# A change to a kernel

A Trainium2 kernel in raw Bass. Each change is traced through the code before it is run; then its result is given, and at the end why.

## The inputs

The reference program's inputs, by name, type and shape:

~~~text
x: float32 [8, 128, 256]
ctx_2048: float32 [8, 128, 256]
L0_attn_ln_w: float32 [256]
L0_attn_ln_b: float32 [256]
L0_attn_in_proj_w: float32 [1288, 256]
L0_attn_dt_bias: float32 [8]
L0_attn_A_log: float32 [8]
L0_attn_Dp: float32 [8]
L0_attn_norm_w: float32 [512]
L0_attn_out_proj_w: float32 [256, 512]
L0_attn_fc1_w: float32 [1024, 256]
L0_attn_fc1_b: float32 [1024]
L0_attn_fc2_w: float32 [256, 1024]
L0_attn_fc2_b: float32 [256]
L0_xattn_wq: float32 [256, 2048]
L0_xattn_wk: float32 [256, 512]
L0_xattn_wv: float32 [256, 512]
L0_xattn_wo: float32 [2048, 256]
L0_xattn_wk_ctx: float32 [256, 512]
L0_xattn_wv_ctx: float32 [256, 512]
L0_xattn_q_norm_w: float32 [128]
L0_xattn_k_norm_w: float32 [128]
L0_ffn_w_router: float32 [8, 256]
L0_ffn_wg: float32 [8, 640, 256]
L0_ffn_wu: float32 [8, 640, 256]
L0_ffn_wd: float32 [8, 256, 640]
L0_ffn_sg: float32 [2, 640, 256]
L0_ffn_su: float32 [2, 640, 256]
L0_ffn_sd: float32 [2, 256, 640]
~~~

## The kernel

This version passes the check below. Parts that the changes do not touch are left out, as marked.

~~~python
from contextlib import ExitStack
import numpy as np
import concourse.bass as bass
from concourse import mybir
ALU = mybir.AluOpType
ACT = mybir.ActivationFunctionType
AX_X = mybir.AxisListType.X
F32 = mybir.dt.float32
F32R = mybir.dt.float32r
U32 = mybir.dt.uint32
I32 = mybir.dt.int32
P = 128
# ... lines 13 to 22 left out
AH, KVH, AD = 16, 4, 128
AREP = AH // KVH
MT = 2
# ... lines 26 to 34 left out
def products(pe, out, lhs, rhs, first, last):
# ... lines 36 to 38 left out
    return pe.matmul(out, ll, rh, start=False, stop=last)
# ... lines 40 to 45 left out
def pool_wait(pool, sem, value, turn, step=1):
    if isinstance(value, int):
# ... lines 48 to 51 left out
def decoder_layer(nc, a, out):
    with ExitStack() as whole:
        dram = lambda name: a[name]
        def scope(ctx):
            sb = lambda name, shape, dt=F32, side=None: ctx.enter_context(nc.sbuf_tensor(name, shape, dt, side=side))
            ps = lambda name, shape: ctx.enter_context(nc.psum_tensor(name, shape, F32))
# ... lines 58 to 67 left out
        sb, ps, sem = scope(whole)
        ident = sb("ident", [P, P])
        x_tok = sb("x_tok", [P, BATCH, DM])
        acc = sb("acc", [P, BATCH, DM])
        s_const = sem("s_const")
        wr = sb("wr", [P, KT, E])
        rank = sb("rank", [P, E])
        s_router = sem("s_router")
        s_zero = sem("s_zero")
        xs = nc.dram_tensor("rows_in", (NBLK * BLK, DM), F32, kind="Internal").ap()
        ys = nc.dram_tensor("rows_out", (NBLK * BLK, DM), F32, kind="Internal").ap()
        with ExitStack() as both:
            weights = AttentionWeights(scope(both)[0])
            state_space_layer(nc, a, scope, ident, x_tok, acc, s_const, weights, wr, rank, s_router)
            cross_attention(nc, a, scope, ident, x_tok, weights, s_zero, xs)
        experts(nc, a, scope, ident, x_tok, acc, wr, rank, s_router, xs, ys, s_zero, out)
class AttentionWeights:
    def __init__(self, sb):
        self.sb = sb
    def place(self):
        sb = lambda name, shape, dt=F32: self.sb(name, shape, dt, side="right")
        self.wq_hi = sb("wq_hi", [P, KT, KVH, AREP * AD], F32R)
        self.wq_lo = sb("wq_lo", [P, KT, KVH, AREP * AD], F32R)
        self.wkv_hi = sb("wkv_hi", [P, 2 * KT, KVH, 2 * AD], F32R)
        self.wkv_lo = sb("wkv_lo", [P, 2 * KT, KVH, 2 * AD], F32R)
        self.cq = sb("cq", [P, AD])
# ... lines 94 to 100 stand in the diff
        self.c_cur = sb("c_cur", [P, DM])
def state_space_layer(nc, a, scope, ident, x_tok, acc, s_const, aw, wr, rank, s_router):
    with ExitStack() as layer:
        sb, ps, sem = scope(layer)
        h_hi = sb("h_hi", [P, KT, TOK], F32R)
        h_lo = sb("h_lo", [P, KT, TOK], F32R)
        win_hi = sb("win_hi", [P, KT, WIN], F32R)
        win_lo = sb("win_lo", [P, KT, WIN], F32R)
        dt = sb("dt", [P, BATCH, NH])
        dta = sb("dta", [P, BATCH, NH])
        wout = sb("wout", [P, PAIRS, DM])
        d_col = sb("d_col", [P, 2, PAIRS // 2])
        nw_col = sb("nw_col", [P, 2, PAIRS // 2])
        upper = sb("upper", [P, P])
        lower = sb("lower", [P, P])
        tri = sb("tri", [P, NH, P])
        s_wout = sem("s_wout")
        s_norm_w = sem("s_norm_w")
        with ExitStack() as part:
            sb, ps, sem = scope(part)
            win_raw = sb("win_raw", [P, KT, RAW])
            fc1_raw = sb("fc1_raw", [P, KT, INTER])
            fc2_raw = sb("fc2_raw", [P, IT1, DM])
# ... lines 124 to 183 left out
            sp = sem("sp")
# ... lines 185 to 210 left out
            with nc.Block() as block:
# ... lines 212 to 239 left out
                def _(act):
# ... lines 241 to 246 left out
                    def fc1_high(k):
                        act.wait_ge(s_fc1[k], 16)
                        act.activation(fc1_hi[:, k, :], fc1_raw[:, k, :], ACT.Copy).then_inc(fc1hi_ready, 1)
                    def fc2_high(k):
                        s = slice(4 * k, 4 * k + 4)
                        act.wait_ge(s_fc2, 16)
                        act.activation(fc2_hi[:, s, :], fc2_raw[:, s, :], ACT.Copy).then_inc(fc2hi_ready, 1)
                    def h_quarter(g):
                        act.wait_ge(s_ln, 32)
                        for k in range(KT):
                            act.wait_ge(hT_ready, 2 * g + k + 1)
                            act.activation(h_f[:, k, g * 256:(g + 1) * 256], bank[(2 * g + k) % 4][:, 0:256],
                                           ACT.Identity, bias=lnb[:, k:k + 1],
                                           scale=lnw[:, k:k + 1]).then_inc(hf_ready, 1)
# ... lines 261 to 276 left out
                    for n in range(NWIN):
                        raw, hi, lo = win_piece(n)
                        act.activation(hi, raw, ACT.Copy).then_inc(winhi_ready, 1)
# ... lines 280 to 284 left out
                    for th in range(2):
                        act.wait_ge(dtp_ready, th + 1)
                        act.activation(dt_row[:, th * HALF:(th + 1) * HALF], bank[th][0:NH, :], ACT.Identity,
# ... lines 288 to 290 left out
                    act.activation(sp_e[:, :, :], sp_abs[:, :, :], ACT.Exp, scale=-1.0).then_inc(spa, 1)
# ... lines 292 to 310 left out
                def _(dve):
# ... lines 312 to 318 left out
                    def scaled(half):
                        dve.wait_ge(rstd_ready, half + 1)
                        for b in range(4 * half, 4 * half + 4):
                            dve.tensor_scalar(xhat[:, b, :], x_tok[:, b, :], mv[:, b, 0:1], rstd[:, b:b + 1],
                                              ALU.subtract, ALU.mult).then_inc(xhat_ready, 1)
                    def fc1_low(k):
                        dve.wait_ge(fc1hi_ready, k + 1)
                        dve.tensor_tensor(fc1_lo[:, k, :], fc1_raw[:, k, :], fc1_hi[:, k, :].bitcast(F32),
                                          ALU.subtract).then_inc(fc1lo_ready, 1)
                    def fc2_low(k):
                        s = slice(4 * k, 4 * k + 4)
                        dve.wait_ge(fc2hi_ready, k + 1)
                        dve.tensor_tensor(fc2_lo[:, s, :], fc2_raw[:, s, :], fc2_hi[:, s, :].bitcast(F32),
                                          ALU.subtract).then_inc(fc2lo_ready, 1)
                    def win_low(n):
                        raw, hi, lo = win_piece(n)
                        dve.wait_ge(winhi_ready, n + 1)
                        dve.tensor_tensor(lo, raw, hi.bitcast(F32), ALU.subtract).then_inc(winlo_ready, 1)
                    def h_split(g):
# ... lines 338 to 341 left out
                        dve.tensor_tensor(h_lo[:, :, s], h_f[:, :, s], h_hi[:, :, s].bitcast(F32),
                                          ALU.subtract).then_inc(hlo_ready, 1)
# ... lines 344 to 349 left out
                    def hidden_split(th, i):
# ... lines 351 to 354 left out
                        dve.tensor_tensor(g_lo[:, i, :], g_f[:, i % 2, :], g_hi[:, i, :].bitcast(F32),
                                          ALU.subtract).then_inc(glo_ready, 1)
# ... lines 357 to 362 left out
                    def softplus():
# ... lines 364 to 372 left out
                        dve.scalar_tensor_tensor(sp_d[:, :, :], sp_u[:, :, :], -1.0, sp_e[:, :, :], ALU.add,
                                                 ALU.subtract).then_inc(sp, 1)
# ... lines 375 to 379 left out
                        dve.tensor_tensor(sp_s[:, :, :], sp_ln[:, :, :], sp_t[:, :, :], ALU.subtract).then_inc(sp, 1)
# ... lines 381 to 491 left out
        with ExitStack() as part:
# ... lines 493 to 514 left out
            aw.place()
# ... lines 516 to 518 left out
            cos, sin, qw, qwr, kw, kwr = [right(name, [P, AD]) for name in ("cos", "sin", "qw", "qwr", "kw", "kwr")]
# ... lines 520 to 527 left out
                     "m_sqs", "m_ss", "m_ve", "m_ry", "m_out", "m_pre", "m_st", "m_mv", "m_ve2", "m_r2", "m_x1",
                     "m_ti")
            (m_const, m_zp, m_cp, m_xp, m_tanh, m_sz, m_c, m_x, m_xt, m_xs, m_tri, m_seg, m_dec,
             m_decm, m_g, m_w, m_y, m_yd, m_yg, m_sq, m_sqs, m_ss, m_ve, m_ry, m_out, m_pre, m_st, m_mv, m_ve2,
             m_r2, m_x1, m_ti) = [sem(n) for n in names]
            w_q, w_kv, w_small, w_tab, w_hi, w_lo = [sem(n) for n in ("w_q", "w_kv", "w_small", "w_tab", "w_hi", "w_lo")]
            NPAIR = BATCH // 2
            def chunk(c, j):
                pick = lambda t: t[:, :, bass.ds(j, 1), :].rearrange("p k g n -> p k (g n)")
                if c == 0:
                    return pick(wq_raw), pick(aw.wq_hi), pick(aw.wq_lo)
                return pick(wkv_raw), pick(aw.wkv_hi), pick(aw.wkv_lo)
            def over_pairs(eng, step):
                for c in range(2):
                    step(0, c, True, False)
                with eng.Fori(1, NPAIR - 1) as j:
                    for c in range(2):
                        step(j, c, False, False)
                for c in range(2):
                    step(NPAIR - 1, c, False, True)
            with nc.Block() as block:
                @block.sync
                def _(sp):
# ... lines 551 to 556 stand in the diff
                    sp.dma_start(wq_raw[:, :, :, :].rearrange("p k g n -> p k (g n)"),
                                 a["wq"].rearrange("(k p) n -> p k n", p=P)).then_inc(w_q, 16)
                    sp.dma_start(wkv_raw[:, :, :, :].rearrange("p k g n -> p k (g n)"),
                                 a["wkv"].rearrange("s (k p) n -> p (s k) n", p=P)).then_inc(w_kv, 16)
                @block.gpsimd
                def _(pool):
                    def triangle(n):
                        pool.wait_ge(m_seg, n)
                        pool.tensor_tensor(tri[:, :, :], upper[:, None, :].broadcast_to([P, NH, P]),
                                           dta[:, bass.ds(n, 1), :].rearrange("p b h -> p (b h)")[:, :, None]
                                           .broadcast_to([P, NH, P]), ALU.mult).then_inc(m_tri, 1)
                    def mask_decays(n, turn):
                        pool_wait(pool, m_dec, n + 1, turn)
                        pool.affine_select(out=dec[:, :, :], in_=dec[:, :, :], pattern=[[0, NH], [1, P]],
                                           compare_op=ALU.is_ge, fill=0.0, base=0,
                                           channel_multiplier=-1).then_inc(m_decm, 1)
                    def norm_scale(n, turn):
                        pool_wait(pool, m_mv, n + 1, turn)
                        pool.tensor_scalar(ve2[:, :], mv2[:, 1:2], 1.0, LN_EPS, ALU.mult, ALU.add).then_inc(m_ve2, 1)
                        pool.wait_ge(m_ve2, n + 1)
                        pool.tensor_tensor(r2[:, :], ve2[:, :], mh[:, :], ALU.pow).then_inc(m_r2, 1)
                    def split_chunk(j, c):
                        raw, hi, lo = chunk(c, j)
                        pool.wait_ge(w_hi, j * 2 + (c + 1))
                        pool.tensor_tensor(lo, raw, hi.bitcast(F32), ALU.subtract).then_inc(w_lo, 1)
                    def step(j, c, first, last):
                        n = j * 2 + c
                        if last and c:
                            split_chunk(j, c)
                        if not (last and c):
                            mask_decays(n + 1, turn_dec)
                        if not last:
# ... lines 589 to 591 left out
                        if not (last and c):
# ... lines 593 to 603 left out
                    pool.tensor_scalar(aw.x_cur[:, :], x_tok[:, 0, :], 1.0, 0.0, ALU.mult, ALU.add).then_inc(w_lo, 1)
                    norm_scale(BATCH - 1, None)
                @block.scalar
                def _(act):
# ... lines 608 to 612 left out
                    def copies(j):
                        two = lambda b: b.rearrange("p (a t) -> p a t", a=2)
                        act.wait_ge(m_g, j * 2)
                        for q in range(2):
                            act.wait_ge(m_cp, j * 2 + (q + 1))
                            act.activation(c_t[:, 2 * q:2 * q + 2, :], two(bc[:, q, :]), ACT.Copy).then_inc(m_c, 1)
                        act.wait_ge(m_xp, j + 1)
                        act.wait_ge(m_yd, j * 2)
                        act.activation(bx_t[:, :, :], two(bx[:, :]), ACT.Copy).then_inc(m_x, 1)
                    def gates(j):
                        act.wait_ge(m_yg, j * 2)
                        for q in range(2):
                            act.wait_ge(m_zp, j * 2 + (q + 1))
                            act.activation(th_z[:, 2 * q:2 * q + 2, :], bz[:, q, :].rearrange("p (a t) -> p a t", a=2),
                                           ACT.Tanh, scale=0.5).then_inc(m_tanh, 1)
                    def step(j, c, first, last):
                        n = j * 2 + c
                        if not (last and c):
# ... lines 631 to 634 left out
                        act.activation(hi, raw, ACT.Copy).then_inc(w_hi, 1)
# ... lines 636 to 638 left out
                        if c and not last:
# ... lines 640 to 646 left out
                def _(dve):
# ... lines 648 to 678 left out
                    def norm(n):
                        dve.wait_ge(m_mv, n + 1)
                        dve.wait_ge(m_r2, n + 1)
                        dve.tensor_scalar(x_tok[:, bass.ds(n, 1), :], pre[:, None, :], mv2[:, 0:1], r2[:, 0:1],
                                          ALU.subtract, ALU.mult).then_inc(m_x1, 1)
                    def step(j, c, first, last):
# ... lines 685 to 696 left out
                        dve.wait_ge(m_sq, n)
                        dve.tensor_tensor(yg[:, :, :], yd[:, :, :], sz[:, :, tk], ALU.mult).then_inc(m_yg, 1)
                        if not (first and c == 0):
                            norm_stats(n - 1)
                        dve.wait_ge(m_sq, n + 1)
                        dve.wait_ge(m_ss, n)
                        dve.tensor_reduce(sqs[:, :], sq[:, :, :].rearrange("p i l -> p l i"), AX_X,
                                          ALU.add).then_inc(m_sqs, 1)
                        if not (last and c):
                            weights(n + 1)
                        if not (last and c):
                            keep_x(n + 1)
                        if not (first and c == 0):
                            norm(n - 1)
                        dve.wait_ge(m_ss, n + 1)
                        dve.wait_ge(m_ry, n)
                        dve.tensor_scalar(ve[:, :], b_ss[:, 0:1], 1.0 / D_IN, 4 * LN_EPS, ALU.mult,
                                          ALU.add).then_inc(m_ve, 1)
                        if c and not last:
                            gates(j + 1)
                    dve.wait_ge(m_const, 2)
                    dve.wait_ge(s_const, 16 * 6)
# ... lines 719 to 730 stand in the diff
                    norm_stats(BATCH - 1)
                    norm(BATCH - 1)
                @block.tensor
                def _(pe):
                    def project(j, dst, col, tiles):
                        tok = bass.ds(j * TW, TW)
                        for i in range(tiles):
                            w = slice(col + i * P, col + (i + 1) * P)
                            for k in range(KT):
                                mm = products(pe, dst[:, i * TW:(i + 1) * TW], (win_hi[:, k, w], win_lo[:, k, w]),
                                              (h_hi[:, k, tok], h_lo[:, k, tok]), k == 0, k == KT - 1)
                        return mm
                    def project_z(j):
                        pe.wait_ge(m_dec, j * 2 + 1)
                        for q in range(2):
                            project(j, bz[:, q, :], Z0 + 2 * q * P, 2).then_inc(m_zp, 1)
                    def project_cbx(j):
                        pe.wait_ge(m_w, j * 2)
                        for q in range(2):
                            project(j, bc[:, q, :], C0 + 2 * q * P, 2).then_inc(m_cp, 1)
                        pe.wait_ge(m_xs, j * 2)
                        project(j, bx[:, :], BX0, 2).then_inc(m_xp, 1)
# ... lines 753 to 775 left out
                    def step(j, c, first, last):
                        n = j * 2 + c
                        if c and not last:
# ... lines 779 to 792 left out
                        elif not last:
# ... lines 794 to 804 left out
                        if c and not last:
# ... lines 806 to 811 left out
def cross_attention(nc, a, scope, ident, x_tok, aw, s_zero, xs):
    NS = BATCH * KVH
    QW = AREP * AD
    MW = MT * P
    with ExitStack() as layer:
        sb, ps, sem = scope(layer)
# ... lines 818 to 821 left out
        with ExitStack() as part:
            sb, ps, sem = scope(part)
            x_cur, c_cur = aw.x_cur, aw.c_cur
# ... lines 825 to 827 left out
            kv_s = sb("kv_s", [P, 2, 2, 2, AD])
# ... lines 829 to 831 left out
            rs = sb("rs", [P, KVH, AREP + 2])
# ... lines 833 to 837 left out
            u3 = sb("u3", [P, AD])
            q_r = sb("q_r", [P, AREP, AD])
            k_r = sb("k_r", [P, 2, AD])
            qT_hi = sb("qT_hi", [P, KVH, QW], F32R)
            qT_lo = sb("qT_lo", [P, KVH, QW], F32R)
            kT_hi = sb("kT_hi", [P, KVH, MW], F32R)
            kT_lo = sb("kT_lo", [P, KVH, MW], F32R)
# ... lines 845 to 848 left out
            prob = sb("prob", [P, 2, AREP, MW])
# ... lines 850 to 863 left out
            b_q = ps("b_q", [P, 512])
            b_kv = ps("b_kv", [P, 512])
            b_w = ps("b_w", [P, 512])
            names = ("a_const", "a_xcur", "a_ctx", "a_xt", "a_xhi", "a_xlo", "a_pj", "a_qs", "a_kvs", "a_sqr", "a_ss",
                     "a_sse", "a_rs", "a_t", "a_qr", "a_u", "a_kr", "a_vhi", "a_vlo", "a_qt", "a_qhi", "a_qlo",
                     "a_khi", "a_klo", "a_s", "a_mx", "a_nb", "a_exp", "a_rec", "a_prob", "a_pt", "a_phi", "a_plo",
                     "a_pv", "a_ohi", "a_olo", "a_wo", "a_pre", "a_st", "a_mv", "a_ve", "a_r1", "a_x2",
                     "w_o", "w_ohi", "w_olo")
            (a_const, a_xcur, a_ctx, a_xt, a_xhi, a_xlo, a_pj, a_qs, a_kvs, a_sqr, a_ss, a_sse, a_rs, a_t, a_qr,
             a_u, a_kr, a_vhi, a_vlo, a_qt, a_qhi, a_qlo, a_khi, a_klo, a_s, a_mx, a_nb, a_exp, a_rec, a_prob,
# ... lines 874 to 876 left out
            def pe_x(pe, b, n):
                if not (isinstance(b, int) and b == 0):
# ... lines 879 to 881 left out
                    pe.wait_ge(a_plo, n - 1)
                for s, t in ((0, x_cur), (1, c_cur)):
                    for k in range(KT):
                        mm = pe.transpose(b_p[:, 0, (2 * s + k) * P:(2 * s + k + 1) * P], t[:, k * P:(k + 1) * P],
                                          ident[:, :])
                mm.then_inc(a_xt, 1)
            def pe_project(pe, b, g, m):
                pe.wait_ge(a_xlo, b + 1)
                if isinstance(m, int) and m in (1, 2):
                    pe.wait_ge(a_qs, m)
                    pe.wait_ge(a_kvs, m)
                elif not (isinstance(m, int) and m == 0):
                    pe.wait_ge(a_qlo, m - 1)
                    pe.wait_ge(a_klo, m - 1)
                for k in range(KT):
                    products(pe, b_q[:, :], (xT_hi[:, 0, k, :], xT_lo[:, 0, k, :]),
                             (aw.wq_hi[:, k, g, :], aw.wq_lo[:, k, g, :]), k == 0, k == KT - 1)
                for s in range(2):
                    for k in range(KT):
                        mm = products(pe, b_kv[:, s * 256:(s + 1) * 256], (xT_hi[:, s, k, :], xT_lo[:, s, k, :]),
                                      (aw.wkv_hi[:, s * KT + k, g, :], aw.wkv_lo[:, s * KT + k, g, :]), k == 0, k == KT - 1)
                mm.then_inc(a_pj, 1)
# ... lines 904 to 909 stand in the diff
                for h in range(AREP):
                    pe.transpose(b_q[:, h * P:(h + 1) * P], q_r[:, h, :], ident[:, :])
                for s in range(2):
                    mm = pe.transpose(b_kv[:, s * P:(s + 1) * P], k_r[:, s, :], ident[:, :])
                mm.then_inc(a_qt, 1)
            def pe_scores(pe, g, n):
                pe.wait_ge(a_qlo, n + 1)
                pe.wait_ge(a_klo, n + 1)
                pe.wait_ge(a_exp, n * AREP)
                for h in range(AREP):
                    o = b_s[:, h // 2, (h % 2) * MW:(h % 2 + 1) * MW]
                    hs = slice(h * P, (h + 1) * P)
                    products(pe, o, (qT_hi[:, g, hs], qT_lo[:, g, hs]), (kT_hi[:, g, :], kT_lo[:, g, :]), True, False)
                    mm = pe.matmul(o, aw.ident[:, :], aw.mask[:, :], start=False, stop=True)
                    if h % 2:
                        mm.then_inc(a_s, 1)
            def pe_turn_p(pe, g, n, xt):
                pe.wait_ge(a_prob, n * AREP + AREP)
                pe.wait_ge(a_plo, n)
                if xt is not None:
                    pe.wait_ge(a_xlo, xt + 1)
                for t in range(MT):
# ... lines 932 to 943 left out
            def pe_out(pe, b, g, n):
                if isinstance(n, int) and n < KVH:
# ... lines 946 to 955 left out
            def pe_step(pe, b, g, first, last):
                n = b * KVH + g
                prev, prev2 = not (first and g == 0), not (first and g < 2)
                x_ahead = g == 1 and not last
                if x_ahead:
                    pe_x(pe, b + 1, n)
                if not (last and g == KVH - 1):
# ... lines 963 to 968 left out
                if not (last and g >= 1):
# ... lines 970 to 972 left out
            def act_x(act, b, m):
                act.wait_ge(a_xt, b + 1)
                act.wait_ge(a_pj, m)
                act.activation(xT_hi[:, :, :, :].rearrange("p s k t -> p (s k t)"), b_p[:, 0, :],
                               ACT.Copy).then_inc(a_xhi, 1)
            def act_copies(act, g, m):
                c = g % 2
                early = isinstance(m, int) and m < 2
                act.wait_ge(a_pj, m + 1)
                if not early:
                    act.wait_ge(a_t, (m - 1) * 3)
                act.activation(q_s[:, c, :, :].rearrange("p h d -> p (h d)"), b_q[:, :], ACT.Copy).then_inc(a_qs, 1)
                if not early:
                    act.wait_ge(a_kr, (m - 1) * 2)
                    act.wait_ge(a_vlo, m - 1)
                act.activation(kv_s[:, c, :, :, :].rearrange("p s c d -> p (s c d)"), b_kv[:, :],
                               ACT.Copy).then_inc(a_kvs, 1)
                act.wait_ge(a_qs, m + 1)
                if not early:
                    act.wait_ge(a_ss, m - 1)
                act.activation(sqr[:, c, 0:AREP, :], q_s[:, c, :, :], ACT.Square).then_inc(a_sqr, 1)
                act.wait_ge(a_kvs, m + 1)
                act.activation(sqr[:, c, AREP:AREP + 2, :], kv_s[:, c, :, 0, :], ACT.Square).then_inc(a_sqr, 1)
# ... lines 996 to 1002 stand in the diff
                act.wait_ge(a_rec, n)
                for h in range(AREP):
                    if h % 2 == 0:
                        act.wait_ge(a_nb, n * 2 + (h // 2 + 1))
                    act.activation(prob[:, g % 2, h, :], b_s[:, h // 2, (h % 2) * MW:(h % 2 + 1) * MW], ACT.Exp,
                                   bias=nb[:, h:h + 1], scale=rs[:, g, h:h + 1],
                                   accum_out=den[:, h:h + 1]).then_inc(a_exp, 1)
            def act_p(act, n):
                act.wait_ge(a_pt, n + 1)
                act.wait_ge(a_pv, n)
                act.activation(pT_hi[:, :, :], b_p[:, :, :], ACT.Copy).then_inc(a_phi, 1)
            def act_o(act, n):
                act.wait_ge(a_pv, n + 1)
                act.wait_ge(a_wo, n)
                act.activation(oT_hi[:, :], b_o[:, :], ACT.Copy).then_inc(a_ohi, 1)
            def act_step(act, b, g, first, last):
                n = b * KVH + g
                if not (first and g < 2):
                    act_o(act, n - 2)
                if g == 1 and not last:
                    act_x(act, b + 1, n + 3)
                if not (last and g == KVH - 1):
                    act_qk(act, (g + 1) % KVH, n + 1)
# ... lines 1026 to 1031 stand in the diff
                    act.wait_ge(w_o, 16 * (g + 1))
                    act.activation(wo_hi[:, g * AREP:(g + 1) * AREP, :], wo_raw[:, :, :], ACT.Copy).then_inc(w_ohi, 1)
            def dve_x(dve, b):
                dve.wait_ge(a_xhi, b + 1)
                dve.tensor_tensor(xT_lo[:, :, :, :].rearrange("p s k t -> p (s k t)"), b_p[:, 0, :],
                                  xT_hi[:, :, :, :].rearrange("p s k t -> p (s k t)").bitcast(F32),
                                  ALU.subtract).then_inc(a_xlo, 1)
            def dve_rotate(dve, g, m):
                hd = AD // 2
                heads = lambda t: t[:, None, :].broadcast_to([P, AREP, AD])
                half = lambda t, o: t[:, None, o:o + hd].broadcast_to([P, AREP, hd])
                c = g % 2
                dve.wait_ge(a_qs, m + 1)
                if not (isinstance(m, int) and m < 2):
                    dve.wait_ge(a_qr, m - 1)
                dve.tensor_tensor(t2[:, c, :, 0:hd], q_s[:, c, :, hd:AD], half(aw.sq, 0), ALU.mult).then_inc(a_t, 1)
                dve.tensor_tensor(t2[:, c, :, hd:AD], q_s[:, c, :, 0:hd], half(aw.sq, hd), ALU.mult).then_inc(a_t, 1)
                dve.tensor_tensor(t1[:, c, :, :], q_s[:, c, :, :], heads(aw.cq), ALU.mult).then_inc(a_t, 1)
            def dve_squares(dve, g, m):
                c = g % 2
                dve.wait_ge(a_sqr, m * 2 + 2)
                dve.wait_ge(a_sse, m)
                dve.tensor_reduce(ss[:, :], sqr[:, c, :, :], AX_X, ALU.add).then_inc(a_ss, 1)
            def dve_v(dve, g, m):
                dve.wait_ge(a_kvs, m + 1)
# ... lines 1057 to 1077 stand in the diff
                for q in range(2):
                    hs = slice(2 * q, 2 * q + 2)
                    dve.wait_ge(a_s, n * 2 + (q + 1))
                    dve.tensor_reduce(mx[:, hs], b_s[:, q, :].rearrange("p (h m) -> p h m", h=2), AX_X,
                                      ALU.max).then_inc(a_mx, 1)
                    dve.wait_ge(a_mx, n * 2 + (q + 1))
                    dve.scalar_tensor_tensor(nb[:, hs], mx[:, hs], -1.0, rs[:, g, hs], ALU.mult,
                                             ALU.mult).then_inc(a_nb, 1)
            def dve_tail(dve, b):
                dve.wait_ge(a_wo, b * KVH + KVH)
                dve.tensor_tensor(pre[:, None, :], b_w[:, None, 0:DM], x_tok[:, bass.ds(b, 1), :],
                                  ALU.add).then_inc(a_pre, 1)
                dve.wait_ge(a_pre, b + 1)
                dve.bn_stats(st[:, :], pre[:, :]).then_inc(a_st, 1)
                met(dve, a_const)
                dve.wait_ge(a_st, b + 1)
                dve.bn_aggr(mv[:, :], st[:, :]).then_inc(a_mv, 1)
            def dve_tail2(dve, b):
                dve.wait_ge(a_r1, b + 1)
                dve.wait_ge(a_mv, b + 1)
                dve.tensor_scalar(x_tok[:, bass.ds(b, 1), :], pre[:, None, :], mv[:, 0:1], r1[:, 0:1],
                                  ALU.subtract, ALU.mult).then_inc(a_x2, 1)
            def dve_step(dve, b, g, first, last):
                n = b * KVH + g
                ahead2 = not (last and g >= 2)
                if ahead2:
                    dve_rotate(dve, (g + 2) % KVH, n + 2)
                if g == 1 and not last:
                    dve_x(dve, b + 1)
                if not (first and g < 2):
                    dve_o(dve, n - 2)
                dve_max(dve, g, n)
                if not (last and g == KVH - 1):
                    dve_qk(dve, (g + 1) % KVH, n + 1)
                if ahead2:
                    dve_squares(dve, (g + 2) % KVH, n + 2)
                    dve_v(dve, (g + 2) % KVH, n + 2)
                dve_rec(dve, n)
                if not (first and g == 0):
# ... lines 1117 to 1124 stand in the diff
                dve.wait_ge(a_exp, n * AREP + AREP)
                dve.wait_ge(a_prob, n * AREP)
                dve.reciprocal(rec[:, :], den[:, :]).then_inc(a_rec, 1)
            def dve_p(dve, n):
                dve.wait_ge(a_phi, n + 1)
                dve.tensor_tensor(pT_lo[:, :, :], b_p[:, :, :], pT_hi[:, :, :].bitcast(F32),
                                  ALU.subtract).then_inc(a_plo, 1)
            def dve_o(dve, n):
                dve.wait_ge(a_ohi, n + 1)
                dve.tensor_tensor(oT_lo[:, :], b_o[:, :], oT_hi[:, :].bitcast(F32),
                                  ALU.subtract).then_inc(a_olo, 1)
            turn = {}
            def pool_kv(pool, g, m):
                hd, c = AD // 2, g % 2
                pool.wait_ge(a_kvs, m + 1)
                pool.wait_ge(a_kr, m * 2)
                pool.tensor_tensor(u1[:, :], kv_s[:, c, 0, 0, :], aw.ck[:, :], ALU.mult).then_inc(a_u, 1)
                pool.tensor_tensor(u2[:, 0:hd], kv_s[:, c, 0, 0, hd:AD], aw.sk[:, 0:hd], ALU.mult).then_inc(a_u, 1)
                pool.tensor_tensor(u2[:, hd:AD], kv_s[:, c, 0, 0, 0:hd], aw.sk[:, hd:AD], ALU.mult).then_inc(a_u, 1)
                pool.wait_ge(a_u, m * 4 + 3)
                pool.tensor_tensor(u3[:, :], u1[:, :], u2[:, :], ALU.add).then_inc(a_u, 1)
            def pool_v(pool, g, m):
                pool.wait_ge(a_vhi, m + 1)
                pool.tensor_tensor(v_lo[:, g, :, :], kv_s[:, g % 2, :, 1, :], v_hi[:, g, :, :].bitcast(F32),
                                   ALU.subtract).then_inc(a_vlo, 1)
            def pool_roots(pool, g, m):
# ... lines 1151 to 1153 left out
                pool.tensor_tensor(rs[:, g, :], sse[:, :], mh[:, :], ALU.pow).then_inc(a_rs, 1)
            def pool_q(pool, g, m):
                pool.wait_ge(a_t, m * 3 + 3)
                pool.wait_ge(a_qt, m)
                pool.tensor_tensor(q_r[:, :, :], t1[:, g % 2, :, :], t2[:, g % 2, :, :], ALU.add).then_inc(a_qr, 1)
            def pool_step(pool, b, g, first, last):
                n = b * KVH + g
                if g == 0 and not last:
                    pool_wait(pool, a_xt, b + 1, turn.get("xt"))
                    pool.tensor_copy(x_cur[:, None, :], x_tok[:, bass.ds(b + 1, 1), :]).then_inc(a_xcur, 1)
                if not (last and g >= 2):
# ... lines 1165 to 1172 left out
                if first:
                    pool.wait_ge(w_ohi, g + 1)
                    pool.tensor_tensor(wo_lo[:, g * AREP:(g + 1) * AREP, :], wo_raw[:, :, :],
                                       wo_hi[:, g * AREP:(g + 1) * AREP, :].bitcast(F32),
                                       ALU.subtract).then_inc(w_olo, 1)
# ... lines 1178 to 1190 left out
            N1, N2, N3 = NS - 3, NS - 2, NS - 1
            LAST = BATCH - 1
            def pe_tail(pe):
                pe_turn_qk(pe, N2)
                pe_scores(pe, 1, N1)
                pe_out(pe, LAST - 1, 3, N1 - 2)
                pe_turn_p(pe, 0, N1 - 1, None)
                pe_scores(pe, 2, N2)
                pe_values(pe, 0, N1 - 1)
                pe_turn_qk(pe, N3)
                pe_turn_p(pe, 1, N1, None)
                pe_out(pe, LAST, 0, N1 - 1)
                pe_scores(pe, 3, N3)
                pe_values(pe, 1, N1)
                pe_turn_p(pe, 2, N2, None)
                pe_out(pe, LAST, 1, N1)
                pe_values(pe, 2, N2)
                pe_turn_p(pe, 3, N3, None)
                pe_out(pe, LAST, 2, N2)
                pe_values(pe, 3, N3)
                pe_out(pe, LAST, 3, N3)
            def act_tail(act):
                act_o(act, N1 - 2)
# ... lines 1214 to 1219 stand in the diff
                act_p(act, N1)
                act_exp(act, 3, N3)
                act_o(act, N1)
                act_p(act, N2)
                act_o(act, N2)
                act_p(act, N3)
                act_o(act, N3)
            def dve_tails(dve):
                dve_rotate(dve, 3, N3)
                dve_o(dve, N1 - 2)
                dve_max(dve, 1, N1)
                dve_qk(dve, 2, N2)
                dve_v(dve, 3, N3)
# ... lines 1233 to 1239 stand in the diff
                dve_o(dve, N1 - 1)
                dve_qk(dve, 3, N3)
                dve_p(dve, N1)
                dve_max(dve, 3, N3)
                dve_tail2(dve, LAST - 1)
                dve_o(dve, N1)
                dve_rec(dve, N3)
                dve_p(dve, N2)
                dve_o(dve, N2)
                dve_p(dve, N3)
                dve_o(dve, N3)
                dve_tail(dve, LAST)
                dve_tail2(dve, LAST)
            def pool_tail(pool):
                for g in range(1, KVH):
                    pool_step(pool, LAST, g, False, True)
            with nc.Block() as block:
                @block.sync
                def _(sp):
                    def context(b):
                        sp.wait_ge(a_xt, b)
                        sp.dma_start(c_cur[:, None, :], a["ctx"][bass.ds(b, 1)].rearrange("b s d -> s b d")
                                     ).then_inc(a_ctx, 16)
                    def out_weights(g):
                        sp.dma_start(wo_raw[:, :, :], a["wo"].rearrange("(h p) n -> p h n", p=P)
                                     [:, g * AREP:(g + 1) * AREP, :]).then_inc(w_o, 16)
                    out_weights(0)
                    sp.wait_ge(a_const, 2)
                    sp.dma_start(xs.rearrange("(p r) d -> p r d", p=P),
                                 zero[:, None, :].broadcast_to([P, NBLK * BLK // P, DM])).then_inc(s_zero, 16)
                    context(1)
                    for g in range(1, KVH):
                        sp.wait_ge(w_olo, g)
                        out_weights(g)
                    with sp.Fori(2, BATCH) as b:
                        context(b)
                @block.tensor
                def _(pe):
                    pe_x(pe, 0, None)
                    pe_project(pe, 0, 0, 0)
                    pe_project(pe, 0, 1, 1)
                    pe_project(pe, 0, 2, 2)
                    pe_turn_qk(pe, 0)
                    over_batches(pe, pe_step, pe_tail)
                @block.scalar
                def _(act):
# ... lines 1286 to 1293 stand in the diff
                    dve_x(dve, 0)
                    for m in range(2):
# ... lines 1296 to 1304 stand in the diff
                    pool.memset(mh[:, :], -0.5).then_inc(a_const, 1)
                    pool.memset(zero[:, :], 0.0).then_inc(a_const, 1)
                    pool.wait_ge(a_const, 2)
                    for name, first in (("ss", KVH + 3), ("rec", KVH + 1), ("xt", 2), ("mv", 1)):
                        turn[name] = counter(pool, f"attn_{name}_turn", first)
                    for m in range(2):
                        pool_kv(pool, m, m)
                        pool_q(pool, m, m)
                        pool_roots(pool, m, m)
                        pool_v(pool, m, m)
                    over_batches(pool, pool_step, pool_tail)
                    pool.wait_ge(a_mv, BATCH)
                    pool.tensor_scalar(ve[:, :], mv[:, 1:2], 1.0, LN_EPS, ALU.mult, ALU.add).then_inc(a_ve, 1)
                    pool.wait_ge(a_ve, BATCH)
                    pool.tensor_tensor(r1[:, :], ve[:, :], mh[:, 0:1], ALU.pow).then_inc(a_r1, 1)
def before_on_bank(u):
    def banks(v):
        return (2 * (v % 2), 2 * (v % 2) + 1) if shared(v // IT) else (v % 4,)
    for v in range(u - 1, -1, -1):
        if set(banks(v)) & set(banks(u)):
            return v
    return -1
def shared(q):
# ... lines 1328 to 1332 left out
def experts(nc, a, scope, ident, x_tok, accm, wr, rank, s_router, xs, ys, s_zero, out):
    NG_ = NBLK + 4
    LASTW = NBLK + 1
    with ExitStack() as layer:
        sb, ps, sem = scope(layer)
# ... lines 1338 to 1370 left out
        earlier = sb("earlier", [P, E, E])
# ... lines 1372 to 1417 left out
        with nc.Block() as block:
# ... lines 1419 to 1474 left out
            def _(pool):
                def split_down(w):
# ... lines 1477 to 1483 left out
                    pool.tensor_tensor(dl, dr, dh.bitcast(F32), ALU.subtract).then_inc(w_dl[c], 1)
                pool.memset(mh[:, :], -0.5).then_inc(f_mh, 1)
                pool.memset(ones[:, :], 1.0).then_inc(f_mh, 1)
                for q in range(4):
                    s = slice(q * 256, (q + 1) * 256)
                    pool.wait_ge(r_hi, q + 1)
                    pool.tensor_tensor(x_lo[:, :, s], x_f[:, :, s], x_hi[:, :, s].bitcast(F32),
                                       ALU.subtract).then_inc(r_lo, 1)
# ... lines 1492 to 1616 left out
            def _(act):
# ... lines 1618 to 1622 left out
                def round_h(u):
# ... lines 1624 to 1627 left out
                    act.activation(h_hi[:, q % 2, i, 0:width(u)], hf[:, u % 3, 0:width(u)], ACT.Copy).then_inc(f_hhi, 1)
                def round_gu(w, s):
# ... lines 1630 to 1634 left out
                    act.activation(gu_hi[c][:, s, :, :], gu_raw[c][:, s, :, :], ACT.Copy).then_inc(w_gh[c], 1)
                def round_x(j):
# ... lines 1637 to 1639 left out
                    act.activation(xT_hi[j % 2][:, :, :].rearrange("p k t -> p (k t)"), bx[j % 2][:, :],
                                   ACT.Copy).then_inc(f_xhi, 1)
                def evict(j, s):
# ... lines 1643 to 1646 left out
                    act.activation(y_sb[n % 4][:, :], bd[s][:, 0:DM], ACT.Copy).then_inc(f_ye, 1)
                act.dma_start(upper[:, :], a["upper"]).then_inc(r_c2, 16)
                turned = (bd[0], bd[1], bx[0], bx[1])
                for q in range(4):
                    act.wait_ge(r_t, q + 1)
                    act.activation(x_f[:, :, q * 256:(q + 1) * 256], turned[q][:, :].rearrange("p (k t) -> p k t", k=KT),
                                   ACT.Copy).then_inc(r_f, 1)
# ... lines 1654 to 1656 left out
                act.activation(eneg[:, :, :], logit[:, :, :], ACT.Exp, scale=-1.0).then_inc(r_e, 1)
# ... lines 1658 to 1686 left out
            def _(dve):
# ... lines 1688 to 1693 left out
                def rest_h(u):
                    q, i, n = u // IT, u % IT, width(u)
                    dve.wait_ge(f_hhi, u + 1)
                    dve.tensor_tensor(h_lo[:, q % 2, i, 0:n], hf[:, u % 3, 0:n], h_hi[:, q % 2, i, 0:n].bitcast(F32),
                                      ALU.subtract).then_inc(f_hlo, 1)
                def rest_gu(w, s):
                    c = w % 2
                    dve.wait_ge(w_gh[c], 2 * (w // 2) + s + 1)
                    dve.tensor_tensor(gu_lo[c][:, s, :, :], gu_raw[c][:, s, :, :], gu_hi[c][:, s, :, :].bitcast(F32),
                                      ALU.subtract).then_inc(w_gl[c], 1)
                def rest_x(j):
                    dve.wait_ge(f_xhi, j + 1)
                    dve.tensor_tensor(xT_lo[j % 2][:, :, :].rearrange("p k t -> p (k t)"), bx[j % 2][:, :],
                                      xT_hi[j % 2][:, :, :].rearrange("p k t -> p (k t)").bitcast(F32),
                                      ALU.subtract).then_inc(f_xlo, 1)
# ... lines 1709 to 1726 left out
                def tables():
# ... lines 1728 to 1730 left out
                    did(dve.tensor_scalar(steps_[:, :], rank[:, 0:4], -float(BLK), 8.0 * BLK, ALU.mult, ALU.add))
# ... lines 1732 to 1750 left out
                def places():
# ... lines 1752 to 1758 left out
                    step(dve.tensor_scalar(base[:, :], first[:, :], float(BLK), -1.0, ALU.mult, ALU.add))
# ... lines 1760 to 1766 left out
                def owners():
# ... lines 1768 to 1771 left out
                    dve.tensor_scalar(own[:, :], own_f[:, :], float(E - 1), None, ALU.min).then_inc(r_own, 1)
# ... lines 1773 to 1790 left out
                def norm(th):
                    dve.wait_ge(f_r, th + 1)
                    for b in range(th * 4, th * 4 + 4):
                        dve.tensor_scalar(y[:, b, :], accm[:, b, :], mv[:, b, 0:1], rstd[:, b:b + 1],
                                          ALU.subtract, ALU.mult).then_inc(f_y, 1)
# ... lines 1796 to 1853 left out
def _host_arrays(inputs):
# ... lines 1855 to 1862 left out
    kw, qw = f(xa + "k_norm_w"), f(xa + "q_norm_w")
# ... lines 1864 to 1871 left out
    return {
# ... lines 1873 to 1883 left out
        "cos": np.cos(emb), "sin": np.sin(emb) * sign,
        "qw": rows(qw), "qwr": rows(turned(qw)), "kw": rows(kw), "kwr": rows(turned(kw)), "mask": mask,
# ... lines 1886 to 1904 left out
~~~

## The check

Each version is built for the chip and then run in the instruction-level simulator with its race detector on. The run must end, and the outputs must be finite and agree with the reference within bounds. A version can fail by a data race, a semaphore race, a deadlock, NaN or inf, wrong values, a read of memory that it has not written, or a refusal by the build. The simulator fills memory that was never written with NaN and refuses most reads of bytes that still belong to an earlier tile.

## Change 1, to the kernel above

~~~diff
--- before.py
+++ after.py
@@ -94,7 +94,8 @@
         self.sq = sb("sq_t", [P, AD])
         self.ck = sb("ck", [P, AD])
         self.sk = sb("sk", [P, AD])
-        self.kw_c = sb("kw_c", [P, AD])
+        self.kw_col = sb("kw_col", [P, 1])
+        self.kw_raw = sb("kw_raw", [P, 1])
         self.mask = sb("mask", [P, MT * P], F32R)
         self.ident = sb("ident_r", [P, P], F32R)
         self.x_cur = sb("x_cur", [P, DM])
@@ -551,6 +552,7 @@
                     sp.dma_start(wr[:, :, :], a["w_router"].rearrange("(k p) e -> p k e", p=P)).then_inc(s_router, 16)
                     sp.dma_start(rank[:, :], a["rank"]).then_inc(s_router, 16)
                     sp.dma_start(aw.c_cur[:, :], a["ctx"][0]).then_inc(w_small, 16)
+                    sp.dma_start(aw.kw_raw[:, :], a["kw"][0].rearrange("(p o) -> p o", o=1)).then_inc(w_small, 16)
                     for t, name in ((cos, "cos"), (sin, "sin"), (qw, "qw"), (qwr, "qwr"), (kw, "kw"), (kwr, "kwr"),
                                     (mask_raw, "mask")):
                         sp.dma_start(t[:, :], a[name]).then_inc(w_small, 16)
@@ -719,12 +721,15 @@
                     keep_x(0)
                     weights(0)
                     gates(0)
-                    dve.wait_ge(w_small, 16 * 8)
+                    dve.wait_ge(w_small, 16 * 9)
                     dve.tensor_tensor(aw.cq[:, :], cos[:, :], qw[:, :], ALU.mult).then_inc(w_tab, 1)
                     dve.tensor_tensor(aw.sq[:, :], sin[:, :], qwr[:, :], ALU.mult).then_inc(w_tab, 1)
-                    dve.tensor_tensor(aw.ck[:, :], cos[:, :], kw[:, :], ALU.mult).then_inc(w_tab, 1)
-                    dve.tensor_tensor(aw.sk[:, :], sin[:, :], kwr[:, :], ALU.mult).then_inc(w_tab, 1)
-                    dve.tensor_scalar(aw.kw_c[:, :], kw[:, :], float(AD) ** 0.5, None, ALU.mult).then_inc(w_tab, 1)
+                    root = float(AD) ** 0.5
+                    dve.scalar_tensor_tensor(aw.ck[:, :], cos[:, :], root, kw[:, :], ALU.mult,
+                                             ALU.mult).then_inc(w_tab, 1)
+                    dve.scalar_tensor_tensor(aw.sk[:, :], sin[:, :], root, kwr[:, :], ALU.mult,
+                                             ALU.mult).then_inc(w_tab, 1)
+                    dve.tensor_scalar(aw.kw_col[:, :], aw.kw_raw[:, :], root, None, ALU.mult).then_inc(w_tab, 1)
                     dve.tensor_copy(aw.mask[:, :], mask_raw[:, :]).then_inc(w_tab, 1)
                     dve.tensor_copy(aw.ident[:, :], ident[:, :]).then_inc(w_tab, 1)
                     over_pairs(dve, step)
@@ -904,6 +909,9 @@
             def pe_turn_qk(pe, m):
                 pe.wait_ge(a_qr, m + 1)
                 pe.wait_ge(a_kr, m * 2 + 2)
+                if not (isinstance(m, int) and m == 0):
+                    pe.wait_ge(a_qlo, m)
+                    pe.wait_ge(a_klo, m)
                 copied = min(max(m, 1) + 2, NS) if isinstance(m, int) else m + 2
                 pe.wait_ge(a_qs, copied)
                 pe.wait_ge(a_kvs, copied)
@@ -996,7 +1004,17 @@
             def act_qk(act, g, m):
                 act.wait_ge(a_qt, m + 1)
                 act.activation(qT_hi[:, g, :], b_q[:, :], ACT.Copy).then_inc(a_qhi, 1)
-                act.activation(kT_hi[:, g, :], b_kv[:, 0:MW], ACT.Copy).then_inc(a_khi, 1)
+                act.activation(kT_hi[:, g, 0:P], b_kv[:, 0:P], ACT.Identity, scale=aw.kw_col[:, 0:1])
+                act.activation(kT_hi[:, g, P:MW], b_kv[:, P:MW], ACT.Copy).then_inc(a_khi, 1)
+            def act_k(act, g, m):
+                c = g % 2
+                act.wait_ge(a_rs, m + 1)
+                act.wait_ge(a_u, m * 4 + 4)
+                act.wait_ge(a_qt, m)
+                act.activation(k_r[:, 1, :], u3[:, :], ACT.Identity, scale=rs[:, g, AREP:AREP + 1]).then_inc(a_kr, 1)
+                act.wait_ge(a_kvs, m + 1)
+                act.activation(k_r[:, 0, :], kv_s[:, c, 1, 0, :], ACT.Identity,
+                               scale=rs[:, g, AREP + 1:AREP + 2]).then_inc(a_kr, 1)
             def act_exp(act, g, n):
                 if not (isinstance(n, int) and n < 2):
                     act.wait_ge(a_pt, n - 1)
@@ -1026,6 +1044,8 @@
                 act_exp(act, g, n)
                 if not (first and g == 0):
                     act_p(act, n - 1)
+                if not (last and g >= 2):
+                    act_k(act, (g + 2) % KVH, n + 2)
                 if not (last and g >= 1):
                     act_copies(act, (g + 3) % KVH, n + 3)
                 if first:
@@ -1057,21 +1077,14 @@
                 if not (isinstance(m, int) and m < KVH):
                     dve.wait_ge(a_pv, m - (KVH - 1))
                 dve.tensor_copy(v_hi[:, g, :, :], kv_s[:, g % 2, :, 1, :]).then_inc(a_vhi, 1)
-            def dve_k(dve, g, m):
-                c = g % 2
-                dve.wait_ge(a_rs, m + 1)
-                dve.wait_ge(a_u, m * 4 + 4)
-                dve.wait_ge(a_qt, m)
-                dve.tensor_scalar(k_r[:, 1, :], u3[:, :], rs[:, g, AREP:AREP + 1], float(AD) ** 0.5, ALU.mult,
-                                  ALU.mult).then_inc(a_kr, 1)
-                dve.scalar_tensor_tensor(k_r[:, 0, :], kv_s[:, c, 1, 0, :], rs[:, g, AREP + 1:AREP + 2], aw.kw_c[:, :],
-                                         ALU.mult, ALU.mult).then_inc(a_kr, 1)
             def dve_qk(dve, g, m):
                 dve.wait_ge(a_qhi, m + 1)
                 dve.tensor_tensor(qT_lo[:, g, :], b_q[:, :], qT_hi[:, g, :].bitcast(F32),
                                   ALU.subtract).then_inc(a_qlo, 1)
                 dve.wait_ge(a_khi, m + 1)
-                dve.tensor_tensor(kT_lo[:, g, :], b_kv[:, 0:MW], kT_hi[:, g, :].bitcast(F32),
+                dve.scalar_tensor_tensor(kT_lo[:, g, 0:P], b_kv[:, 0:P], aw.kw_col[:, 0:1],
+                                         kT_hi[:, g, 0:P].bitcast(F32), ALU.mult, ALU.subtract)
+                dve.tensor_tensor(kT_lo[:, g, P:MW], b_kv[:, P:MW], kT_hi[:, g, P:MW].bitcast(F32),
                                   ALU.subtract).then_inc(a_klo, 1)
             def dve_max(dve, g, n):
                 dve.wait_ge(a_exp, n * AREP)
@@ -1117,8 +1130,6 @@
                     dve_p(dve, n - 1)
                 if g == 1 and not first:
                     dve_tail(dve, b - 1)
-                if ahead2:
-                    dve_k(dve, (g + 2) % KVH, n + 2)
                 if g == 2 and not first:
                     dve_tail2(dve, b - 1)
             def dve_rec(dve, n):
@@ -1214,6 +1225,7 @@
                 act_qk(act, 2, N2)
                 act_exp(act, 1, N1)
                 act_p(act, N1 - 1)
+                act_k(act, 3, N3)
                 act_exp(act, 2, N2)
                 act_o(act, N1 - 1)
                 act_qk(act, 3, N3)
@@ -1233,7 +1245,6 @@
                 dve_squares(dve, 3, N3)
                 dve_rec(dve, N1)
                 dve_p(dve, N1 - 1)
-                dve_k(dve, 3, N3)
                 dve_max(dve, 2, N2)
                 dve_tail(dve, LAST - 1)
                 dve_rec(dve, N2)
@@ -1286,8 +1297,10 @@
                     act_x(act, 0, 0)
                     act_copies(act, 0, 0)
                     act_copies(act, 1, 1)
+                    act_k(act, 0, 0)
                     act_copies(act, 2, 2)
                     act_qk(act, 0, 0)
+                    act_k(act, 1, 1)
                     over_batches(act, act_step, act_tail)
                 @block.vector
                 def _(dve):
@@ -1296,9 +1309,7 @@
                         dve_rotate(dve, m, m)
                         dve_squares(dve, m, m)
                         dve_v(dve, m, m)
-                    dve_k(dve, 0, 0)
                     dve_qk(dve, 0, 0)
-                    dve_k(dve, 1, 1)
                     over_batches(dve, dve_step, dve_tails)
                 @block.gpsimd
                 def _(pool):
~~~

### Trace

1. The diff by hunk:
   - `AttentionWeights`: `kw_c` [P,AD] becomes `kw_col` and `kw_raw`, both [P,1].
   - sync, first part: one more DMA, `a["kw"][0]` into `kw_raw`, on `w_small`.
   - Vector tables: wait 16*9; `ck` and `sk` gain the factor sqrt(AD); `kw_col` replaces `kw_c`.
   - `pe_turn_qk`: new waits on `a_qlo` and `a_klo`.
   - `act_qk`: `kT_hi` in two writes, the first scaled by `kw_col`. `act_k` is new, writing `k_r` and raising `a_kr`.
   - `act_step`: calls `act_k` after `act_p`.
   - `dve_k` removed; `dve_qk` writes `kT_lo` in two parts.
   - `dve_step`, both tails and both prologues: the k calls move from Vector to Scalar.

2. Tables. The sync queue puts `c_cur`, `kw_raw` and seven tables on `w_small`: 1+1+7 = 9, so 16*9 is the full count and all data has landed. `w_tab` had cq, sq, ck, sk, kw_c, mask, ident = 7; it still has 7. `rows(kw)` gives equal rows, and `[0]` has AD = 128 = P elements, so `kw_raw[p] = kw[p]`. `kw_col` is written in the earlier block, before the attention block. Space: 512 bytes per partition leave and two small columns come, so nothing grows.

3. Values. Old `k_r[:, 1]` was u3 * rs * root, with u3 = kv*ck + turned kv*sk. The root is now inside both `ck` and `sk`, and the product is unchanged. Old `k_r[:, 0]` was kv * rs * kw[d] * root along the free axis. After the transpose, d is the partition of `b_kv[:, 0:P]`, so a per-partition scale by `kw_col` gives the same product. Slot s=0 of `k_r` goes to columns 0:P, which matches the scaled half. `kT_lo` is b_kv*kw_col - kT_hi on the same columns, and P:MW stays a plain split.

4. Operands. `scalar_tensor_tensor(kT_lo..., b_kv, aw.kw_col, kT_hi.bitcast(F32))` has one PSUM tensor, one SBUF tensor and a pointer scalar. The Trainium skill's PSUM page allows at most one PSUM tensor input and does not count pointer scalars. All operands start at partition 0. Scalar's ACTIVATE takes a [128,1] pointer scale and may read PSUM. Default bias with a non-Copy function already appears in `ACT.Tanh, scale=0.5`.

5. Does an increment only on the second half cover the first? `act_qk` raises `a_khi` at the second write, and `dve_qk` raises `a_klo` at the second. The Trainium skill's PSUM page calls the Scalar and Vector queues strict FIFO and ties engine increments to completion; it states in-order completion explicitly only for matmuls. The two halves of each pair are disjoint columns, so neither reads the other. Vector reads `kT_hi[:, g, 0:P]` only after the later Scalar instruction has completed. This leans on in-order execution of the engine, and it is the thinnest link in the change.

6. Prologue by hand. Scalar: copies(0), copies(1), k(0), copies(2), qk(0), k(1).
   - k(0) needs `a_rs`>=1, `a_u`>=4, `a_qt`>=0, `a_kvs`>=1. Pool kv(0), q(0), roots(0) need only copies(0) and Vector's rotate(0) and squares(0).
   - copies(2) needs `a_t`>=3, `a_kr`>=2, `a_vlo`>=1, `a_ss`>=1; k(0) supplies `a_kr` = 2.
   - `pe_turn_qk(0)` needs `a_kr`>=2 and `a_qs`>=3, reached after copies(2).
   - k(1) needs `a_qt`>=1, `a_u`>=8, `a_rs`>=2. Pool kv(1) needs `a_kr`>=2, q(1) needs `a_qt`>=1. All are reachable.

7. Middle step n. Scalar: o(n-2), qk(n+1), exp(n), p(n-1), k(n+2), copies(n+3). k(n+2) needs `a_qt`>=n+2, already met by qk(n+1), and `a_rs`>=n+3 from squares(n+2), which Vector runs before `dve_rec(n)`. Vector there needs `a_s` for max(n) and `a_qhi`, `a_khi` for qk(n+1), all ahead of k(n+2) on Scalar. Could Pool stand behind `dve_tail(b-1)` at g=1? That tail needs `a_wo`>=4b, that is out(n-2), fed by o(n-2), also earlier. No cycle appears. Part of `pool_step` is left out, but no shown Scalar product after k(n+2) feeds its inputs.

8. Tail. Scalar k(N3) follows p(N1-1). Pool kv(N3) needs `a_kr`>=2*N3, supplied by k(N2) in the last batch's g=0 step. Vector does v(N3) and squares(N3) before rec(N1). The chain closes, and each m gets exactly one k.

9. Orders that went with `dve_k`. PE's wait on `a_kr` used to imply that Vector had finished klo(m-1) before `b_kv` was overwritten. For m = 1, Scalar's `a_kr` does not imply that; the added `pe.wait_ge(a_qlo, m)` and `pe.wait_ge(a_klo, m)` do. For m=1 they ask for 1, from `dve_qk(0)`; for N3 they ask for N3, from qk(N2). Neither needs the turn being issued.

10. Vector also lost `wait_ge(a_rs, m + 1)`, yet `dve_max` reads `rs[:, g, hs]`. Is that read ordered after Pool's write? It waits `a_s` 2n+1; scores(n) waits `a_klo`>=n+1; qk(n) waits `a_khi`, after `a_qt`>=n+1; turn_qk(n) waits `a_kr`>=2n+2; `act_k(n)` waits `a_rs`>=n+1. The chain is complete.

11. Reuse. `k_r` is rewritten after `a_qt`>=m, so PE's earlier transposes are done. `u3` is rewritten behind pool_kv's `a_kr`>=2m. `kv_s` slot m%2 is rewritten in copies(m) after `a_kr`>=2(m-1), which covers k(m-2), and `a_vlo`>=m-1. `rs` slot g is reread by `act_k(m)` ahead of exp(m) on the same queue, and `dve_rec(m)` waits for all of exp(m); the guard in `pool_roots` is left out. `pe_out` and `pe_values` waits on `b_w` and `b_o` are partly left out; nothing shown ties them to `a_kr`.

12. Weighing. Values, counts, space and operands agree, and no wait cycle is found. The riskiest new access is PE's overwrite of `b_kv` after k moved engines, closed by `pe.wait_ge(a_klo, m)`. The remaining doubt is the uncounted first half in `act_qk` and `dve_qk`, and unseen waits that may have leaned on Vector raising `a_kr`. The forecast is a pass.

Verdict before the run: it passes the check (chance of passing: 80 in 100).

### Result

The version passed the check. It also gave the right result on a Trainium2 chip.

## Why change 1 passed

A near version failed with a data race:

~~~text
PsumBankConflict: PSUM bank conflict (core 0): PE WRITE(b_q) and the earlier DVE READ(b_q) both use PSUM bank 5, partitions 0-31, and nothing orders them: the earlier instruction is DVE instruction #286 and engine PE is only synchronized with DVE instructions through #284.
Prior Instruction I-3680 : DVE TensorTensor wait:S[a_qhi]>=1 out=[dt.float32r@qT_lo_set:[[2048, 128], [1, 512]]] in=[dt.float32@b_q_set:[[512, 128], [1, 512]], dt.float32@qT_hi_set:[[2048, 128], [1, 512]]] op=AluOpType.subtract  update:S[a_qlo]++1
[cut]
~~~

From that version to this one:

~~~diff
--- before.py
+++ after.py
@@ -910,4 +910,7 @@
                 pe.wait_ge(a_qr, m + 1)
                 pe.wait_ge(a_kr, m * 2 + 2)
+                if not (isinstance(m, int) and m == 0):
+                    pe.wait_ge(a_qlo, m)
+                    pe.wait_ge(a_klo, m)
                 copied = min(max(m, 1) + 2, NS) if isinstance(m, int) else m + 2
                 pe.wait_ge(a_qs, copied)
~~~

The place most easily broken is PE's reuse of `b_q` and `b_kv` in `pe_turn_qk`. In the kernel before the change, Vector ran `dve_qk(dve, 0, 0)` and then `dve_k(dve, 1, 1)`. PE's `pe.wait_ge(a_kr, m * 2 + 2)`, 4 for m = 1, therefore also placed PE behind Vector's reads of both banks for m = 0.

After the change Scalar raises `a_kr` in `act_k`. Scalar's `act_k(act, 1, 1)` can finish while Vector is still in `dve_qk`, so the same wait says nothing about those reads. The added `pe.wait_ge(a_qlo, m)` and `pe.wait_ge(a_klo, m)` restore the order. For m = 1 they ask for 1, which `dve_qk` for m = 0 supplies without needing turn 1, so no cycle arises.

The near version lacks exactly these waits. Its message names a PE write of `b_q` against Vector's read that waits `S[a_qhi]>=1` and updates `a_qlo`: the first low-part subtraction. The PE instruction is cut; it is likely a transpose of `pe_turn_qk` for m = 1.

The message gives the deciding rule: accesses by two engines to one PSUM bank and the same partitions must be ordered. The Trainium skill's PSUM page agrees, calling such a collision a hardware error. The near version on a chip: not run.

The trace in hindsight. The forecast was right, and step 9 decided it: it saw that `a_kr` from Scalar no longer covers Vector's reads for m = 1, and gave the right counts, 1 for m = 1 and N3 for the last. Step 12 speaks only of `b_kv`; the message names `b_q`, guarded by `a_qlo`. The pass settles, for the simulator, step 5's doubt about incrementing only after the second half, and step 12's doubt about waits that leaned on Vector raising `a_kr`. The separate chip run gave the right result, but does not prove every order there. Steps 7 and 11 rested partly on left-out lines of `pool_step`, `pool_roots`, `pe_out` and `pe_values`; step 8 also needs the left-out `over_batches` to run the last batch's g = 0 step.

To carry over. When a semaphore's increment moves to another engine, check for each waiter which earlier reads on the old engine that wait also covered, above all reads of a PSUM bank the waiter overwrites, and find the wait that covers them now.
